# A change to a kernel

A Trainium2 kernel in raw Bass. Each change is traced through the code before it is run; then its result is given, and at the end why.

## The inputs

From the reference program:

~~~python
kernel_name = 'mk_decoder_preln_d2_seqx_r4_845cf4'
~~~

The reference program's inputs, by name, type and shape:

~~~text
x: float32 [8, 112, 512]
ctx_512: float32 [8, 375, 128]
L0_attn_Wq: float32 [512, 2048]
L0_attn_bq: float32 [2048]
L0_attn_Wk: float32 [512, 512]
L0_attn_bk: float32 [512]
L0_attn_Wv: float32 [512, 512]
L0_attn_bv: float32 [512]
L0_attn_Wo: float32 [2048, 512]
L0_attn_bo: float32 [512]
L0_attn_sinks: float32 [32]
L0_xattn_Wq: float32 [2048, 512]
L0_xattn_w_kc_q: float32 [16, 128, 384]
L0_xattn_w_kc_kv: float32 [16, 128, 128]
L0_xattn_W_qr: float32 [16, 384, 64]
L0_xattn_W_kr: float32 [16, 128, 64]
L0_xattn_Wo: float32 [512, 2048]
L0_ffn_w_fc: float32 [2048, 512]
L0_ffn_w_proj: float32 [512, 2048]
L1_attn_Wq: float32 [2048, 512]
L1_attn_Wk: float32 [512, 512]
L1_attn_Wv: float32 [512, 512]
L1_attn_Wo: float32 [512, 2048]
L1_xattn_Wq: float32 [512, 512]
L1_xattn_Wkv_expand: float32 [1024, 128]
L1_xattn_Wout: float32 [512, 512]
L1_ffn_Wg: float32 [2, 512, 8]
L1_ffn_bg: float32 [2, 8]
L1_ffn_Wup: float32 [6, 512, 256]
L1_ffn_bup: float32 [6, 256]
L1_ffn_Wsw: float32 [6, 256, 256]
L1_ffn_bsw: float32 [6, 256]
L1_ffn_Wdn: float32 [6, 256, 512]
L1_ffn_bdn: float32 [6, 512]
L1_ffn_Wsu: float32 [512, 512]
L1_ffn_bsu: float32 [512]
L1_ffn_Wsa: float32 [256, 256]
L1_ffn_bsa: float32 [256]
L1_ffn_Wsd: float32 [512, 512]
L1_ffn_bsd: float32 [512]
~~~

## The kernel

This version passes the check below. Parts that the changes do not touch are left out, as marked.

~~~python
from contextlib import ExitStack
from itertools import islice
import numpy as np
import concourse.bass as bass
from concourse import mybir
F = mybir.dt.float32
R = mybir.dt.float32r
A = mybir.AluOpType
ACT = mybir.ActivationFunctionType
AX = mybir.AxisListType
NB, S, D, L = 8, 112, 512, 375
T = NB * S
P, NT = 128, NB * S // 128
# ... lines 14 to 16 left out
EXPERTS = (6, 7, 0, 1, 2, 3, 4, 5)
# ... lines 18 to 29 left out
def stream_plan():
# ... lines 31 to 38 left out
    kinds += [("kv2", 0)] + [("q2", i) for i in range(2)] + [("o2", i) for i in range(2)]
# ... lines 40 to 53 left out
def build(nc, g):
# ... lines 55 to 60 left out
    first_up = piece["up", EXPERTS[0]][0]
    with ExitStack() as ctx:
# ... lines 63 to 161 left out
        RES = at("RES", [P, NT, D], F, rKV)
# ... lines 163 to 198 left out
        def upon(sem, *point):
            return handle(sem), value[sem, point] if live[0] else 1
# ... lines 201 to 238 left out
        def round_w(e, k):
            n = width(k)
            e.wait_ge(*upon(f"sp_stg{k % NSTG}", k))
            if cut_no[k] >= NHL:
                e.wait_ge(*upon(*freed[cuts[cut_no[k] - NHL]]))
            e.activation(slot(k)[:, 0, 0:n], stg[k % NSTG][:, 0:n], ACT.Copy).then_inc(*done("act_w", k))
# ... lines 245 to 262 left out
            e.tensor_scalar(dst, x[:, t, :], mv[:, k, 0:1], rs[:, k, 2:3], A.subtract, A.mult).then_inc(*done("dve_ln", tag, t, "xn"))
# ... lines 264 to 266 left out
        def ln_turn(e, tag, t, src, bank):
            e.wait_ge(*upon("dve_ln", tag, t, "xn"))
            turn4(e, src, bank).then_inc(*done("pe_ln", tag, t))
        def ln_hi(e, tag, t, bank):
            e.wait_ge(*upon("pe_ln", tag, t))
            e.activation(XTt(0, t), k4(bank), ACT.Copy).then_inc(*done("act_ln", tag, t, "hi"))
        def ln_lo(e, tag, t, bank):
            e.wait_ge(*upon("act_ln", tag, t, "hi"))
            e.tensor_tensor(XTt(1, t), k4(bank), XTt(0, t).bitcast(F), A.subtract).then_inc(*done("dve_ln", tag, t, "lo"))
# ... lines 276 to 278 left out
        def pe_proj0(e):
# ... lines 280 to 289 left out
            ln_turn(e, "x", 0, xn[0], 4)
            blank2(4)
            ln_turn(e, "x", 1, xn[1], 5)
# ... lines 293 to 296 left out
            for b in range(2):
                ln_turn(e, "x", 2 + b, xn[b], 6 + b)
                value0(e, b, 1)
            for vh in range(2):
# ... lines 301 to 303 left out
                ln_turn(e, "x", 4 + vh, xn[vh], 4 + vh)
            for u, (kind, i, half) in enumerate(units0):
# ... lines 306 to 320 left out
                if u == 0:
                    ln_turn(e, "x", 6, xn[0], 6)
# ... lines 323 to 338 left out
        def act_proj0(e):
# ... lines 340 to 343 left out
            ln_hi(e, "x", 0, 4)
            round_w(e, 0)
            ln_hi(e, "x", 1, 5)
            round_w(e, 1)
            ln_root(e, "x", 2)
            ln_root(e, "x", 3)
            ln_hi(e, "x", 2, 6)
            ln_hi(e, "x", 3, 7)
            round_w(e, 2)
            ln_root(e, "x", 4)
            ln_root(e, "x", 5)
            ln_hi(e, "x", 4, 4)
            round_w(e, 3)
            ln_root(e, "x", 6)
            ln_hi(e, "x", 5, 5)
            ln_hi(e, "x", 6, 6)
            for k in (4, 5, 6):
                round_w(e, k)
            for k in range(7, 15):
                round_w(e, k)
# ... lines 364 to 378 left out
        def dve_proj0(e):
# ... lines 380 to 401 left out
            ln_lo(e, "x", 0, 4)
            rest_w(e, 0)
            ln_lo(e, "x", 1, 5)
# ... lines 405 to 408 left out
            ln_lo(e, "x", 2, 6)
            ln_lo(e, "x", 3, 7)
# ... lines 411 to 418 left out
            ln_lo(e, "x", 4, 4)
# ... lines 420 to 422 left out
            ln_lo(e, "x", 5, 5)
# ... lines 424 to 426 left out
            ln_lo(e, "x", 6, 6)
# ... lines 428 to 482 left out
        def pe_att0(e):
            def scores(w):
                b, s = w // 2, w % 2
                for i in range(4):
                    e.wait_ge(*(upon("act_a0", "exp", 2 * w - 2 + i // 2) if w else upon("dve_p0", 16 + i // 2, i % 2)))
# ... lines 488 to 507 left out
            def turn(u):
                e.wait_ge(*upon("pool_a0", "p", u))
                e.wait_ge(*(upon("act_a0", "pt", u - 1) if u else upon("dve_v0", 5)))
# ... lines 511 to 513 left out
            def values(u):
                b, kvh = u // 4, 4 * (u // 2 % 2) + 2 * (u % 2)
                e.wait_ge(*upon("act_a0", "pt", u))
# ... lines 517 to 548 left out
        def act_att0(e):
            def turned(u):
# ... lines 551 to 553 left out
                e.activation(PT[u % 2][:, :, :].rearrange("p (i j) s -> p i j s", i=2), pairv(4),
                             ACT.Copy).then_inc(*done("act_a0", "pt", u))
            def power(u):
# ... lines 557 to 560 left out
                e.activation(Sk[k][:, :, :].rearrange("p (i j) s -> p i j s", i=2), unit0(u), ACT.Exp,
                             scale=0.125).then_inc(*done("act_a0", "exp", u))
# ... lines 563 to 569 left out
            for w in range(W0 + 2):
# ... lines 571 to 575 left out
                if w in (2, 3):
                    round_w(e, piece["o0", w - 1][0])
# ... lines 578 to 589 left out
        def dve_att0(e):
# ... lines 591 to 596 left out
            def sums(u):
                k = u % 4
                e.wait_ge(*upon("act_a0", "exp", u))
# ... lines 600 to 646 left out
        def pe_out(e, tag, kind, n, ln, rows, held, skip_last=False, lows=None, beside=None):
# ... lines 648 to 658 left out
            for t in range(NT):
# ... lines 660 to 673 left out
                if t:
                    ln_turn(e, ln, t - 1, rows(t - 1), t - 1)
            for c in (n - 3, n - 1):
                freed[piece[kind, c // 2][0]] = f"pe_{tag}", "t", NT - 1
            if not skip_last:
                ln_turn(e, ln, NT - 1, rows(NT - 1), NT - 1)
        def residual(e, tag, t, bank=None):
            e.wait_ge(*upon(f"pe_{tag}", "t", t))
            e.tensor_tensor(x[:, t, :], PS[:, t if bank is None else bank, :], x[:, t, :], A.add).then_inc(*done(f"dve_{tag}", "x", t))
            e.wait_ge(*upon(f"dve_{tag}", "x", t))
# ... lines 684 to 695 left out
        def act_o0(e):
            for c in range(12):
                o_hi(e, "o0", c + 4)
                if c % 2 and c < 10:
                    round_w(e, piece["o0", 0][0] + 3 + c // 2)
            key_hi(e, 0)
            for t in range(NT):
# ... lines 703 to 705 left out
                if t:
                    ln_hi(e, "lnx", t - 1, t - 1)
# ... lines 708 to 711 left out
            ln_hi(e, "lnx", NT - 1, NT - 1)
        def dve_o0(e):
            for c in range(12):
                o_lo(e, "o0", c + 4)
            for t in range(NT):
                residual(e, "o0", t)
                ln_front(e, "lnx", t, xn[t % 2][:, :], ("pe_ln", "lnx", t - 2) if t > 1 else None)
                if t:
                    ln_lo(e, "lnx", t - 1, t - 1)
# ... lines 721 to 724 left out
            ln_lo(e, "lnx", NT - 1, NT - 1)
# ... lines 726 to 812 left out
        def pe_q(e):
# ... lines 814 to 818 left out
            for st in range(2, 10):
# ... lines 820 to 824 left out
                for half in range(2):
                    if hp:
                        e.wait_ge(*upon("dve_q", "qr", hp - 1, half))
                    elif half:
# ... lines 829 to 831 left out
                    for kc in range(4):
                        if hp == 0 and half == 0 and kc == 2:
                            ln_turn(e, "lnx", NT - 1, xn[0], NT - 1)
# ... lines 835 to 955 left out
        def x_scores(e, u):
# ... lines 957 to 960 left out
            if u > 1:
                e.wait_ge(*upon("act_x", "exp", u - 2))
# ... lines 963 to 972 left out
        def pe_x(e):
            for st in range(UX + 4):
# ... lines 975 to 1000 left out
                if st == UX:
                    e.wait_ge(*upon("act_x", "exp", UX - 2))
                    value_of(e, 0)
                if st == UX + 2:
                    value_of(e, 1)
                    e.wait_ge(*upon("act_x", "exp", UX - 1))
                    e.wait_ge(*upon("act_mag", 15))
                    e.matmul(PS[:, 2, 0:16], C("ones"), gam[:, :, 8:16], start=True, stop=True).then_inc(*done("pe_thr"))
        def act_x(e):
            for st in range(UX + 3):
# ... lines 1011 to 1017 left out
                if st < UX:
# ... lines 1019 to 1025 left out
                    last.then_inc(*done("act_x", "exp", st))
                if st in (4, 10, 16):
                    round_w(e, piece["ox", st // 6][0])
# ... lines 1029 to 1040 left out
        def dve_x(e):
            for st in range(UX + 4):
                if 0 < st < UX:
                    x_largest(e, st)
                if 0 <= st - 1 < UX:
                    u = st - 1
                    k = u % 4
                    e.wait_ge(*upon("act_x", "exp", u))
# ... lines 1049 to 1071 left out
        def ox_hi(e, c, part=1):
# ... lines 1073 to 1075 left out
            elif part == 0:
# ... lines 1077 to 1084 left out
        def value_of(e, j):
# ... lines 1086 to 1089 left out
            elif j > 2:
# ... lines 1091 to 1219 left out
        def act_ox(e):
            round_w(e, first_ox + 3)
            for c in range(OX):
                if c < OX - 3:
                    round_w(e, first_ox + c + 4)
# ... lines 1225 to 1261 left out
        def pe_ffn(e):
            def turn(t, c4):
# ... lines 1264 to 1267 left out
                elif t == 0:
# ... lines 1269 to 1285 left out
            for st in range(NT + 2):
                f, p, r = at_step(st)
                for n in range(4):
                    if f is not None:
                        if n == 0:
                            e.wait_ge(*upon("dve_fq", "lo", f))
                        elif st == 0 and n in (1, 3):
# ... lines 1293 to 1306 left out
                    if r is not None and n == 2:
                        ln_turn(e, "lnf", r, xn[r % 2], 7)
# ... lines 1309 to 1312 left out
        def act_ffn(e):
# ... lines 1314 to 1318 left out
            for st in range(NT + 2):
                f, p, r = at_step(st)
                for n in range(4):
# ... lines 1322 to 1332 left out
                    if r is not None and n == 2:
                        ln_hi(e, "lnf", r, 7)
# ... lines 1335 to 1345 left out
                if st in (4, 5):
                    round_w(e, first_ox + OX + st - 3)
        def dve_ffn(e):
# ... lines 1349 to 1383 left out
                e.tensor_scalar(xn[k][:, :], x[:, t, :], mvl[:, k, 0:1], rsl[:, k, 2:3], A.subtract, A.mult).then_inc(*done("dve_ln", "lnf", t, "xn"))
            quant_scale(e, NT - 1)
            for st in range(NT + 2):
                f, p, r = at_step(st)
                for n in range(4):
# ... lines 1389 to 1395 left out
                    if r is not None and n == 2:
                        ln_lo(e, "lnf", r, 7)
# ... lines 1398 to 1440 left out
        def pe_proj1(e):
            for u in range(2, len(units1)):
                if u == 3:
                    ln_turn(e, "lnf", NT - 1, xn[0], 7)
# ... lines 1445 to 1458 left out
        def act_proj1(e):
            ln_hi(e, "lnf", NT - 1, 7)
            for k in range(piece["q1", 3][0], piece["o1", 1][0]):
                round_w(e, k)
            for vh in range(2):
# ... lines 1464 to 1466 left out
                round_w(e, piece["o1", 1 + vh][0])
        def dve_proj1(e):
            ln_lo(e, "lnf", NT - 1, 7)
# ... lines 1470 to 1492 left out
        def pe_att1(e):
            e.wait_ge(*upon("pool_p1", len(units1) - 1))
            e.wait_ge(*upon("act_v1", 1, 7))
            for st in range(U1 + 4):
# ... lines 1497 to 1507 left out
                if 0 <= st - 4 < U1:
                    u = st - 4
                    e.wait_ge(*upon("act_a1", "pt", u))
# ... lines 1511 to 1517 left out
        def turn8(e, tag, u):
            e.wait_ge(*upon(f"pool_{tag}", "p", u))
            if u:
                e.wait_ge(*upon(f"act_{tag}", "pt", u - 1))
# ... lines 1522 to 1524 left out
        def turned8(e, tag, u):
# ... lines 1526 to 1528 left out
            e.activation(PT[u % 2][:, :, :].rearrange("p (i j) s -> p i j s", i=2), pairv(4),
                         ACT.Copy).then_inc(*done(f"act_{tag}", "pt", u))
        def sum8(e, tag, u):
            k = u % 4
            e.wait_ge(*upon(f"act_{tag}", "exp", u))
# ... lines 1534 to 1540 left out
        def act_att1(e):
            for st in range(U1 + 4):
                if 0 <= st - 3 < U1:
                    turned8(e, "a1", st - 3)
                if st < U1:
                    k = st % 4
                    e.wait_ge(*upon("dve_a1", "sub", st))
                    e.activation(Sb[k][:, :, :], Sb[k][:, :, :], ACT.Exp, scale=128.0 ** -0.5).then_inc(*done("act_a1", "exp", st))
# ... lines 1549 to 1579 left out
        def act_o1(e):
            o1 = piece["o1", 0][0]
            for c in range(12):
                o_hi(e, "o1", c + 4)
                if c % 2 and c < 11:
                    round_w(e, o1 + c // 2 + 3)
# ... lines 1586 to 1592 left out
            e.activation(W2[:, 0, :], stg[k % NSTG][:, :], ACT.Copy).then_inc(*done("act_kv2"))
            for t in range(NT):
                if t == NT - 1:
                    round_w(e, o1 + 10)
                ln_root(e, "ln2", t)
                if t:
                    ln_hi(e, "ln2", t - 1, t - 1)
                if t == 1:
                    round_w(e, o1 + 9)
        def dve_o1(e):
            for c in range(12):
                o_lo(e, "o1", c + 4)
                if c == 6:
                    e.wait_ge(*upon("act_o1", "kc"))
                    e.tensor_tensor(KC[:, 1, :, :], kc_[:, :, :], KC[:, 0, :, :].bitcast(F), A.subtract).then_inc(*done("dve_o1", "kc"))
            for t in range(NT):
                residual(e, "o1", t)
                ln_front(e, "ln2", t, xn[t % 2][:, :], ("pe_ln", "ln2", t - 2) if t > 1 else None)
                if t:
                    ln_lo(e, "ln2", t - 1, t - 1)
        def pool_o1(e):
            o1 = piece["o1", 0][0]
            for k in range(o1 + 3, o1 + 8):
                rest_w(e, k)
            k = piece["kv2", 0][0]
            e.wait_ge(*upon("act_kv2"))
            e.tensor_tensor(W2[:, 1, :], stg[k % NSTG][:, :], W2[:, 0, :].bitcast(F), A.subtract).then_inc(*done("pool_kv2"))
            freed[k] = ("pool_kv2",)
            for k in range(o1 + 9, o1 + 11):
                rest_w(e, k)
        def query2(e, u, bank):
            half, i, e_ = u // 4, u // 2 % 2, u % 2
            k = piece["q2", i][0]
            if half == 0 and e_ == 0:
                has_w(e, k)
            project(e, slot(k), 128 * e_, half, bank).then_inc(*done("pe_q2", "q", u))
            if half and e_:
                freed[k] = "pe_q2", "q", u
        def query2_out(e, u, bank):
            half, i, e_ = u // 4, u // 2 % 2, u % 2
            e.wait_ge(*upon("pe_q2", "q", u))
            e.activation(Q2[:, 4 * half:4 * half + 4, 2 * i + e_, :], psv(bank), ACT.Copy).then_inc(*done("act_q2", u))
        def key2(e, c, half, bank):
            mm3(e, PS[:, bank, 0:HT], W2[:, 0, c * 128:(c + 1) * 128], W2[:, 1, c * 128:(c + 1) * 128],
                KC[:, 0, 4 * half:4 * half + 4, :], KC[:, 1, 4 * half:4 * half + 4, :], True, True).then_inc(*done("pe_q2", "k", c, half))
        def value2(e, b, bank):
            mm3(e, PS[0:S, bank, :], KC[:, 0, b, :], KC[:, 1, b, :], W2[:, 0, 512:1024], W2[:, 1, 512:1024], True,
                True).then_inc(*done("pe_q2", "v", b))
        def value2_out(e, b, bank):
            e.wait_ge(*upon("pe_q2", "v", b))
            e.tensor_copy(V2[:, b, :], PS[0:S, bank, :]).then_inc(*done("dve_q2", "v", b))
        K_BANK, Q_BANK = (7, 0, 1, 2), (7, 0, 1, 2)
        def pe_q2(e):
            e.wait_ge(*upon("pool_kv2"))
            e.wait_ge(*upon("dve_o1", "kc"))
            for c in range(4):
                if c:
                    e.wait_ge(*upon("dve_ln", "ln2", K_BANK[c], "lo"))
                key2(e, c, 0, K_BANK[c])
            for b in range(2):
                e.wait_ge(*upon("dve_ln", "ln2", 3 + b, "lo"))
                value2(e, b, 3 + b)
            for u in range(4):
                e.wait_ge(*upon("act_q2", "k", u))
                query2(e, u, Q_BANK[u])
                if u == 0:
                    ln_turn(e, "ln2", NT - 1, xn[0], NT - 1)
        def act_q2(e):
            for c in range(4):
                e.wait_ge(*upon("pe_q2", "k", c, 0))
                e.activation(K2[:, c, 0:HT], PS[:, K_BANK[c], 0:HT], ACT.Copy).then_inc(*done("act_q2", "k", c))
            query2_out(e, 0, Q_BANK[0])
            ln_hi(e, "ln2", NT - 1, NT - 1)
            query2_out(e, 1, Q_BANK[1])
            query2_out(e, 2, Q_BANK[2])
            query2_out(e, 3, Q_BANK[3])
        def dve_q2(e):
            value2_out(e, 0, 3)
            value2_out(e, 1, 4)
            ln_lo(e, "ln2", NT - 1, NT - 1)
# ... lines 1673 to 1678 stand in the diff
                    if w:
                        e.wait_ge(*upon("act_a2", "exp", 2 * w - 2 + i // 2))
                    e.matmul(PS[0:S, i, 0:HT], one[0:S, 0:S], maskR[:, :].unsqueeze(1).to_broadcast([S, 4, S]), start=True,
                             stop=True)
                for c in range(4):
                    for i in range(4):
                        p = slice(32 * i, 32 * i + 32)
                        last = e.matmul(PS[0:S, i, c * S:(c + 1) * S], Q2[p, w, c, :], K2[p, c, w * S:(w + 1) * S],
                                        start=False, stop=True, skip_group_check=True)
                        if c == 3:
                            last.then_inc(*done("pe_a2", "sc", w, i))
            def less(u):
                e.wait_ge(*upon("dve_a2", "mx", u))
                for i in range(2):
                    last = e.matmul(PS[0:S, 2 * (u % 2) + i, 0:HT], one[0:S, 0:S], r4(nmr[:, u % 4, 4 * i:4 * i + 4], S),
                                    start=False, stop=True, skip_group_check=True)
                last.then_inc(*done("pe_a2", "sub", u))
            def values(w):
                e.wait_ge(*upon("act_a2", "pt", 2 * w + 1))
                e.wait_ge(*(upon("dve_a2", "lo", w - 1) if w else upon("dve_ln", "ln2", NT - 1, "lo")))
                for c in range(4):
                    for i in range(4):
                        last = e.matmul(PS[32 * i:32 * i + 32, 6, c * S:(c + 1) * S],
                                        V2[:, w, 128 * c + 32 * i:128 * c + 32 * i + 32], PT[i // 2][:, 4 * (i % 2) + c, :],
                                        start=True, stop=True)
                last.then_inc(*done("pe_a2", "pv", w))
            def ahead(w):
                if w < 4:
                    if w:
                        e.wait_ge(*upon("dve_q2", "v" if w == 3 else "k", *((2,) if w == 3 else (w - 1, 1))))
                    else:
# ... lines 1710 to 1716 stand in the diff
                if w < 4:
                    e.wait_ge(*upon("act_q2", 4 + w))
                    key2(e, w, 1, FILL)
                elif w == 4:
                    e.wait_ge(*upon("dve_q2", "v", 3))
                    value2(e, 4, FILL)
                elif w < 8:
                    e.wait_ge(*upon("dve_o2", "x", w - 5))
                    value2(e, w, FILL)
            def behind(w):
                if w in (2, 3):
                    e.wait_ge(*upon("dve_q2", "k", w, 1))
                    value2(e, w, FILL)
            e.wait_ge(*upon("dve_q2", "v", 1))
            e.wait_ge(*upon("act_a2", "mask"))
            e.wait_ge(*upon("act_q2", 3))
            for w in range(NB + 2):
                if w == 4:
                    e.wait_ge(*upon("act_q2", 7))
# ... lines 1736 to 1746 stand in the diff
                if w > 1:
                    e.wait_ge(*upon("dve_q2", "v", w - 2))
                    values(w - 2)
                between(w)
                if w < NB:
                    less(2 * w + 1)
                if 0 < w <= NB:
                    turn8(e, "a2", 2 * w - 2)
                behind(w)
        def parts2(hl, w):
            return XT[:, hl, :, w * S:(w + 1) * S]
        def act_att2(e):
            def power(u):
                if u > 3:
                    e.wait_ge(*upon("pe_a2", "tr", u - 4))
                e.wait_ge(*upon("pe_a2", "sub", u))
                e.activation(Sb[u % 4][:, :, :].rearrange("p (i j) s -> p i j s", i=2), pairv(2 * (u % 2)), ACT.Exp,
                             scale=float(np.float32(1.0) / np.sqrt(np.float32(32.0)))).then_inc(*done("act_a2", "exp", u))
            def turned(u):
                if u > 1:
                    e.wait_ge(*upon("pe_a2", "pv", u // 2 - 1))
                e.wait_ge(*upon("pe_a2", "tr", u))
                e.activation(PT[u % 2][:, :, :].rearrange("p (i j) s -> p i j s", i=2), pairv(4),
                             ACT.Copy).then_inc(*done("act_a2", "pt", u))
            def hi(w):
                e.wait_ge(*upon("pe_a2", "pv", w))
                e.activation(parts2(0, w), psv(6), ACT.Copy).then_inc(*done("act_a2", "hi", w))
# ... lines 1774 to 1786 stand in the diff
                    power(2 * w)
                if w > 1:
                    hi(w - 2)
                if w < NB:
                    power(2 * w + 1)
                if 0 < w <= NB:
# ... lines 1793 to 1801 stand in the diff
                e.wait_ge(*upon("pe_a2", "sc", u // 2, 2 * (u % 2) + 1))
                e.tensor_reduce(nmr[:, k, :], pairv(2 * (u % 2)), AX.X, A.max, negate=True).then_inc(*done("dve_a2", "mx", u))
            for w in range(NB + 2):
                if 0 < w <= NB:
                    sum8(e, "a2", 2 * w - 1)
# ... lines 1807 to 1813 stand in the diff
                    e.wait_ge(*upon("pe_q2", "k", w, 1))
                    e.tensor_copy(K2[:, w, HT:2 * HT], PS[:, FILL, 0:HT]).then_inc(*done("dve_q2", "k", w, 1))
                elif w < 8:
                    value2_out(e, w, FILL)
                if w > 1:
# ... lines 1819 to 1827 stand in the diff
                    norm2(e, 2)
                if w < NB:
                    sum8(e, "a2", 2 * w)
                if w in (2, 3):
                    value2_out(e, w, FILL)
        def pool_att2(e):
            for w in range(NB + 1):
                if w:
                    share8(e, "a2", 2 * w - 1)
                if w < NB:
                    share8(e, "a2", 2 * w)
                if w in (1, 3):
                    rest_w(e, piece["o2", w // 2][0])
                if w == NB:
                    rest_w(e, first_up)
        def output2(e, t, bank):
            for c in range(4):
                k = piece["o2", c // 2][0]
                if t == 0 and c % 2 == 0:
                    has_w(e, k)
                s, o = slice(t * P, (t + 1) * P), c % 2 * 512
                last = mm3(e, PS[:, bank, :], XT[:, 0, c, s], XT[:, 1, c, s], slot(k)[:, 0, o:o + 512], slot(k)[:, 1, o:o + 512],
                           c == 0, c == 3)
            last.then_inc(*done("pe_o2", "t", t))
            if t == NT - 1:
                for i in range(2):
                    freed[piece["o2", i][0]] = "pe_o2", "t", t
        def stat(t):
            return ((q6[:, t, :], qmv[:, t, :], qrs[:, t, :]) if t < 4 else
                    (st6[:, t % 2, 0, :], mv[:, t % 2, :], rs[:, t % 2, :]) if t < 6 else (st6[:, 0, 1, :], mvl[:, 0, :], rsl[:, 0, :]))
        def stats2(e, t):
            s6, m, r = stat(t)
            e.bn_stats(s6, x[:, t, :]).then_inc(*done("dve_ln", "lne", t, "st"))
            e.wait_ge(*upon("dve_ln", "lne", t, "st"))
            e.bn_aggr(m, s6).then_inc(*done("dve_ln", "lne", t, "mv"))
        def norm2(e, t):
            s6, m, r = stat(t)
            e.wait_ge(*upon("act_ln", "lne", t, "root"))
            e.reciprocal(r[:, 2:3], r[:, 1:2]).then_inc(*done("dve_ln", "lne", t, "rstd"))
            e.wait_ge(*upon("dve_ln", "lne", t, "rstd"))
            e.tensor_scalar(RES[:, t, :], x[:, t, :], m[:, 0:1], r[:, 2:3], A.subtract, A.mult).then_inc(*done("dve_ln", "lne", t, "xn"))
        def root2(e, t):
            s6, m, r = stat(t)
# ... lines 1871 to 1903 stand in the diff
        def first_piece(G):
            return first_up + 24 * (G // 8)
        def up_piece(G):
            return first_piece(G) + max(3 * (G % 8) - 1, 0)
        def sw_piece(G):
            return first_piece(G) + max(3 * (G % 8), 1)
        def dn_piece(G):
            return first_piece(G) + min(3 * (G % 8) + 4, 23)
        def half_of(ap, h):
            return ap[..., h * HT:(h + 1) * HT]
        def sums(G, t):
            return (x if G > 7 else ACC)[:, t, :]
        def pe_moe(e):
            def up(G, h):
                k = up_piece(G)
                w = has_w(e, k) if h == 0 else slot(k)
                for ch in range(2):
                    if G:
                        e.wait_ge(*upon("dve_m", "pr", G - 1, h, ch))
                    for kc in range(4):
                        o = kc * 256 + ch * 128
                        last = mm3(e, PS[:, 2 * h + ch, 0:HT], w[:, 0, o:o + 128], w[:, 1, o:o + 128], half_of(XT[:, 0, kc, :], h),
                                   half_of(XT[:, 1, kc, :], h), kc == 0, kc == 3)
                    last.then_inc(*done("pe_m", "up", G, h, ch))
                freed[k] = "pe_m", "up", G, 1, 1
            def sw(G, h):
                k = sw_piece(G)
                w = has_w(e, k) if h == 0 else slot(k)
                e.wait_ge(*upon("dve_m", "h", G, h, 1))
                for ch in range(2):
                    if G or h:
                        e.wait_ge(*upon("act_m", "silu", G if h else G - 1, 1 - h, ch))
                    for kc in range(2):
                        o = kc * 256 + ch * 128
                        last = mm3(e, PS[:, 4 + ch, 0:HT], w[:, 0, o:o + 128], w[:, 1, o:o + 128], half_of(Hh[:, 0, kc, :], h),
                                   half_of(Hh[:, 1, kc, :], h), kc == 0, kc == 1)
                    last.then_inc(*done("pe_m", "sw", G, h, ch))
                freed[k] = "pe_m", "sw", G, 1, 1
            def dn(G, tiles):
                k = dn_piece(G)
                w = has_w(e, k) if 0 in tiles else slot(k)
                for t in tiles:
                    s = slice(t * P, (t + 1) * P)
                    if t == 0 or t == 3:
                        e.wait_ge(*upon("dve_m", "p", G, t // 3, 1))
                    if t > 1:
                        e.wait_ge(*upon("dve_m", "sum", G, t - 2))
                    elif G % 8:
                        e.wait_ge(*upon("dve_m", "sum", G - 1, 6 - t))
                        if G % 8 == 1:
                            e.wait_ge(*upon("act_g", "wT", G // 8, 1))
                    else:
                        e.wait_ge(*upon("dve_g", "gt", G // 8))
                    for ch in range(2):
                        last = mm3(e, PS[:, 6 + t % 2, :], Ph[G % 2][:, 0, ch, s], Ph[G % 2][:, 1, ch, s],
                                   w[:, 0, ch * 512:(ch + 1) * 512], w[:, 1, ch * 512:(ch + 1) * 512], ch == 0,
                                   ch == 1 and G % 8 != 1)
                    if G == 1 and t == 0:
                        e.wait_ge(*upon("dve_g", "bias3"))
                    if G % 8 == 1:
                        last = e.matmul(PS[:, 6 + t % 2, :], wT[:, s], bias3[:, :], start=False, stop=True)
                    last.then_inc(*done("pe_m", "dn", G, t))
                freed[k] = "pe_m", "dn", G, 6
            def logits(it, half):
                if it:
                    e.wait_ge(*upon("dve_m", "sum", 7, 6))
                else:
                    e.wait_ge(*upon("sp_sml"))
                for c in range(2):
                    for kc in range(4):
                        o = it * 32 + kc * 8
                        last = e.matmul(PS[32 * kc:32 * kc + 8, 6 + half, 0:HT], M("wg")[:, o:o + 8],
                                        half_of(XT[:, c, kc, :], half).bitcast(F), start=c == 0, stop=c == 1)
                last.then_inc(*done("pe_g", "rows", it, half))
            def logits_turn(it):
                for half in range(2):
                    e.wait_ge(*upon("act_g", "rows", it, half))
                for t in range(NT):
                    last = tr(e, PS[:, 6 + t // 4, t % 4 * P:t % 4 * P + P], lg[:, :, :].rearrange("p a c -> p (a c)")[:, t * P:(t + 1) * P], P)
                last.then_inc(*done("pe_g", "logits", it))
            def spread(it):
                e.wait_ge(*upon("act_g", "again", it))
                e.wait_ge(*upon("dve_m", "sum", 8 * it, 6))
                for t in range(NT):
                    last = tr(e, PS[0:24, 6 + t // 4, t % 4 * P:t % 4 * P + P], gw3[:, t, :].bitcast(F), P)
                    if t % 4 == 3 or t == NT - 1:
                        last.then_inc(*done("pe_g", "wT", it, t // 4))
            def turn(t):
                e.wait_ge(*upon("dve_m", "sum", 7, t))
                if t > 1:
                    e.wait_ge(*upon("dve_ln", "lnm", t - 2, "lo"))
                else:
                    e.wait_ge(*upon("act_m", "silu", 7, 1, t))
                turn4(e, ACC[:, t, :], 4 + t % 2).then_inc(*done("pe_ln", "lnm", t))
# ... lines 1998 to 2004 stand in the diff
                if G == 8:
                    turn(NT - 1)
                    logits(1, 0)
                    e.wait_ge(*upon("dve_ln", "lnm", NT - 1, "lo"))
                if G % 8 == 2:
                    spread(G // 8)
                up(G, 1)
                sw(G, 0)
                if G % 8:
                    dn(G - 1, range(3))
                else:
                    logits(G // 8, 1)
                sw(G, 1)
                if G % 8 == 0:
                    logits_turn(G // 8)
                else:
                    dn(G - 1, range(3, NT))
                if G % 8 == 7:
                    for t in range(NT):
                        dn(G, [t])
                        if G == 7 and t:
                            turn(t - 1)
                if G == 7:
                    e.wait_ge(*upon("dve_ln", "lnm", 3, "lo"))
        def act_moe(e):
            def up(G, h):
                n = EXPERTS[G % 8]
                for ch in range(2):
                    if G:
                        e.wait_ge(*upon("pe_m", "sw", G - 1, h, 1))
                    e.wait_ge(*upon("pe_m", "up", G, h, ch))
                    e.activation(half_of(Hh[:, 0, ch, :], h), PS[:, 2 * h + ch, 0:HT], ACT.Identity,
                                 bias=M("bup")[:, 2 * n + ch:2 * n + ch + 1], scale=1.0).then_inc(*done("act_m", "h", G, h, ch))
            def sw(G, h):
                n = EXPERTS[G % 8]
                for ch in range(2):
                    e.wait_ge(*upon("pe_m", "sw", G, h, ch))
                    e.activation(GG[h][:, ch, :], PS[:, 4 + ch, 0:HT], ACT.Silu, bias=M("bsw")[:, 2 * n + ch:2 * n + ch + 1],
                                 scale=1.0).then_inc(*done("act_m", "silu", G, h, ch))
                for ch in range(2):
                    if G > 1:
                        e.wait_ge(*upon("pe_m", "dn", G - 2, 6))
                    e.wait_ge(*upon("dve_m", "pr", G, h, ch))
                    e.activation(half_of(Ph[G % 2][:, 0, ch, :], h), PR[h][:, ch, :], ACT.Copy).then_inc(*done("act_m", "p", G, h, ch))
            def next_w(k):
                if k + 3 < len(order):
                    round_w(e, k + 3)
            def hi(t):
                e.wait_ge(*upon("pe_ln", "lnm", t))
                e.activation(XTt(0, t), k4(4 + t % 2), ACT.Copy).then_inc(*done("act_ln", "lnm", t, "hi"))
            for G in range(16):
                up(G, 0)
                if G == 0:
                    ln_hi(e, "lne", NT - 1, 4)
                if G == 8:
                    hi(NT - 1)
                if G % 8 == 2:
                    for j in range(2):
                        n = (4, 3)[j] * P
                        e.wait_ge(*upon("pe_g", "wT", G // 8, j))
                        e.activation(wT[:, j * 512:j * 512 + n], PS[0:24, 6 + j, 0:n], ACT.Copy).then_inc(*done("act_g", "wT", G // 8, j))
                up(G, 1)
                if G == 0:
                    e.wait_ge(*upon("sp_again", 1))
                    e.activation(bias3[:, :], M("bdn", 24), ACT.Copy).then_inc(*done("act_g", "bias"))
                next_w(up_piece(G))
                sw(G, 0)
                if G % 8 == 0:
                    for half in range(2):
                        e.wait_ge(*upon("pe_g", "rows", G // 8, half))
                        e.activation(lg[:, half, :], PS[:, 6 + half, 0:HT], ACT.Copy).then_inc(*done("act_g", "rows", G // 8, half))
                sw(G, 1)
                next_w(sw_piece(G))
                if G % 8 == 1:
                    e.wait_ge(*upon("dve_g", "gw", G // 8))
                    e.activation(gw3[:, :, 0:8], gw[:, :, :], ACT.Copy).then_inc(*done("act_g", "first", G // 8))
                if G % 8:
                    next_w(dn_piece(G - 1))
                if G % 8 == 1:
                    e.wait_ge(*upon("pool_g", "rest", G // 8))
# ... lines 2085 to 2087 left out
                else:
                    e.wait_ge(*upon("dve_g", "sub", G // 8))
                    e.activation(gw[:, :, :], gw[:, :, :], ACT.Exp).then_inc(*done("act_g", "exp", G // 8))
# ... lines 2091 to 2095 left out
        def dve_moe(e):
            def gate(it, part):
# ... lines 2098 to 2109 left out
                if part == 2:
# ... lines 2111 to 2113 left out
                    e.wait_ge(*upon("act_g", "exp", it))
# ... lines 2115 to 2158 left out
            def add(G, tiles):
                for t in tiles:
                    n, out = EXPERTS[G % 8], sums(G, t)
                    e.wait_ge(*upon("pe_m", "dn", G, t))
                    if G == 0:
                        e.tensor_tensor(out, PS[:, 6, :] if t % 2 == 0 else PS[:, 7, :], RES[:, t, :], A.add).then_inc(*done("dve_m", "sum", G, t))
# ... lines 2165 to 2176 left out
                e.tensor_tensor(XTt(1, t), k4(4 + t % 2), XTt(0, t).bitcast(F), A.subtract).then_inc(*done("dve_ln", "lnm", t, "lo"))
# ... lines 2178 to 2188 left out
            for G in range(16):
                up(G, 0)
                if G == 0:
                    ln_lo(e, "lne", NT - 1, 4)
# ... lines 2193 to 2220 left out
        def pool_moe(e):
# ... lines 2222 to 2224 left out
            for G in range(16):
# ... lines 2226 to 2234 left out
                if G == 1:
                    for t in range(NT):
                        e.wait_ge(*upon("dve_ln", "lne", t, "xn"))
                        e.tensor_tensor(x[:, t, :], x[:, t, :], RES[:, t, :], A.add).then_inc(*done("pool_m", "x", t))
# ... lines 2239 to 2329 left out
        def vector(e):
            for stage in (dve_proj0, dve_att0, dve_o0, dve_q, dve_x, dve_ox, dve_ffn, dve_proj1, dve_att1, dve_o1, dve_q2,
                          dve_att2, dve_o2, dve_moe):
# ... lines 2333 to 2389 left out
def lay_out(I):
# ... lines 2391 to 2433 left out
    q2, o2 = I["L1_xattn_Wq"].T, I["L1_xattn_Wout"].T.reshape(4, 128, 512)
    for i in range(2):
        put("q2", i, kmajor(q2[:, 256 * i:256 * i + 256]))
        put("o2", i, o2[2 * i:2 * i + 2].transpose(1, 0, 2).reshape(128, 1024))
# ... lines 2438 to 2481 left out
~~~

## The check

Each version is built for the chip and then run in the instruction-level simulator with its race detector on. The run must end, and the outputs must be finite and agree with the reference within bounds. A version can fail by a data race, a semaphore race, a deadlock, NaN or inf, wrong values, a read of memory that it has not written, or a refusal by the build. The simulator fills memory that was never written with NaN and refuses most reads of bytes that still belong to an earlier tile. The race detector takes semaphore waits and drains, with what follows from them, as order. Queue order serves between TensorE's matmuls and transposes, except in the row-tile case below; on another engine it does not order a compute instruction's write after an earlier compute instruction's read, whatever the distance. It also counts as data races, when nothing orders them, two engines on one PSUM bank and 32-partition quadrant, reads included; two matmuls from different row tiles of one tiling mode into one bank and quadrant; and two Pool instructions in which different Q7 cores both read or both write the same 16 partitions, the cores being counted from each operand's start partition. A wait on an engine's compute instruction covers its earlier compute instructions. Most reads of SBUF or PSUM bytes last written under another tensor's name are refused, padding included.

## Change 1, to the kernel above

~~~diff
--- before.py
+++ after.py
@@ -1673,6 +1673,7 @@
         def pool_q2(e):
             pass
         FILL = 7
+        O2_BANK, LN_BANK = (FILL, FILL, FILL, 0, 2, 3, FILL), (0, 1, 4, 5, 2, 3)
         def pe_att2(e):
             def scores(w):
                 for i in range(4):
@@ -1710,7 +1711,7 @@
                         e.wait_ge(*upon("act_q2", 1))
                         e.wait_ge(*upon("dve_ln", "ln2", NT - 1, "lo"))
                     query2(e, 4 + w, FILL)
-                elif 4 < w < 9:
+                elif 4 < w < 8:
                     e.wait_ge(*upon("dve_q2", "v", w - 1))
                     output2(e, w - 5, FILL)
             def between(w):
@@ -1736,11 +1737,23 @@
                     e.wait_ge(*upon("dve_q2", "k", 3, 1))
                 if w < NB:
                     scores(w)
+                if w == NB:
+                    e.wait_ge(*upon("act_a2", "exp", 2 * NB - 2))
+                    e.wait_ge(*upon("dve_a2", "lo", 4))
+                    output2(e, 3, O2_BANK[3])
+                if w > NB:
+                    e.wait_ge(*upon("dve_o2", "x", 3))
+                    for t in range(2):
+                        ln_turn(e, "lne", t, RES[:, t, :], LN_BANK[t])
                 if w > 1:
                     turn8(e, "a2", 2 * w - 3)
+                if w == NB:
+                    e.wait_ge(*upon("act_a2", "exp", 2 * NB - 1))
+                    e.wait_ge(*upon("dve_a2", "lo", 5))
+                    output2(e, 4, O2_BANK[4])
                 if w > NB:
-                    for t in range(2):
-                        ln_turn(e, "lne", t, RES[:, t, :], t)
+                    e.wait_ge(*upon("dve_a2", "lo", 6))
+                    output2(e, 5, O2_BANK[5])
                 ahead(w)
                 if w < NB:
                     less(2 * w)
@@ -1774,13 +1787,14 @@
             e.wait_ge(*upon("pe_ln", "ln2", NT - 1))
             e.activation(maskR[:, :], C("mask1", S), ACT.Copy).then_inc(*done("act_a2", "mask"))
             for w in range(NB + 2):
+                if w > NB:
+                    for t in range(2):
+                        ln_hi(e, "lne", t, LN_BANK[t])
                 if w > 1:
                     turned(2 * w - 3)
                 if w == NB:
                     for t in range(3):
                         root2(e, t)
-                elif w > NB:
-                    ln_hi(e, "lne", 0, 0)
                 if w < 4:
                     query2_out(e, 4 + w, FILL)
                 if w < NB:
@@ -1793,9 +1807,10 @@
                     turned(2 * w - 2)
                 if w in (1, 3):
                     round_w(e, piece["o2", w // 2][0])
+                if w == NB - 1:
+                    round_w(e, first_up)
                 if w == NB:
                     root2(e, 3)
-                    round_w(e, first_up)
         def dve_att2(e):
             def largest(u):
                 k = u % 4
@@ -1807,7 +1822,17 @@
                 if w < NB:
                     largest(2 * w)
                 if 4 < w < 9:
-                    residual(e, "o2", w - 5, FILL)
+                    residual(e, "o2", w - 5, O2_BANK[w - 5])
+                if w == NB:
+                    norm2(e, 0)
+                    norm2(e, 1)
+                    residual(e, "o2", 4, O2_BANK[4])
+                if w > NB:
+                    residual(e, "o2", 5, O2_BANK[5])
+                    stats2(e, 4)
+                    for t in range(2):
+                        ln_lo(e, "lne", t, LN_BANK[t])
+                    norm2(e, 3)
                 if w < NB:
                     largest(2 * w + 1)
                 if w < 4:
@@ -1819,9 +1844,6 @@
                     e.wait_ge(*upon("act_a2", "hi", w - 2))
                     e.tensor_tensor(parts2(1, w - 2), psv(6), parts2(0, w - 2).bitcast(F),
                                     A.subtract).then_inc(*done("dve_a2", "lo", w - 2))
-                if w == NB:
-                    norm2(e, 0)
-                    norm2(e, 1)
                 if 4 < w < 9:
                     stats2(e, w - 5)
                 if w == NB:
@@ -1871,33 +1893,35 @@
             e.wait_ge(*upon("dve_ln", "lne", t, "mv"))
             e.activation(r[:, 1:2], m[:, 1:2], ACT.Sqrt, bias=eps[:, 0:1], scale=1.0).then_inc(*done("act_ln", "lne", t, "root"))
         def pe_o2(e):
-            for t in range(4, NT):
-                e.wait_ge(*upon("dve_a2", "lo", NB - 1 if t == NT - 1 else t + 1))
-                if t == 4:
-                    e.wait_ge(*upon("act_a2", "pt", 2 * NB - 1))
-                output2(e, t, t)
-                ln_turn(e, "lne", t - 2, RES[:, t - 2, :], t - 2)
-            ln_turn(e, "lne", 5, RES[:, 5, :], 5)
+            e.wait_ge(*upon("act_a2", "pt", 2 * NB - 1))
+            for t in range(2, 4):
+                ln_turn(e, "lne", t, RES[:, t, :], LN_BANK[t])
+            e.wait_ge(*upon("dve_a2", "lo", NB - 1))
+            output2(e, NT - 1, O2_BANK[NT - 1])
+            e.wait_ge(*upon("dve_o2", "x", 5))
+            for t in range(4, 6):
+                ln_turn(e, "lne", t, RES[:, t, :], LN_BANK[t])
             e.wait_ge(*upon("dve_ln", "lne", 3, "lo"))
         def act_o2(e):
-            ln_hi(e, "lne", 1, 1)
+            root2(e, 4)
             for t in range(2, NT - 1):
-                if t < 5:
-                    root2(e, t + 2)
-                ln_hi(e, "lne", t, t)
+                if t % 2 == 0:
+                    root2(e, 5 + t // 4)
+                ln_hi(e, "lne", t, LN_BANK[t])
                 if t == 3:
                     for k in (1, 2):
                         round_w(e, first_up + k)
         def dve_o2(e):
-            ln_lo(e, "lne", 0, 0)
-            norm2(e, 3)
-            ln_lo(e, "lne", 1, 1)
-            for t in range(4, NT):
-                residual(e, "o2", t)
-                stats2(e, t)
-                ln_lo(e, "lne", t - 2, t - 2)
-                norm2(e, t)
-            ln_lo(e, "lne", 5, 5)
+            stats2(e, 5)
+            norm2(e, 4)
+            ln_lo(e, "lne", 2, LN_BANK[2])
+            norm2(e, 5)
+            ln_lo(e, "lne", 3, LN_BANK[3])
+            residual(e, "o2", 6, O2_BANK[6])
+            stats2(e, 6)
+            ln_lo(e, "lne", 4, LN_BANK[4])
+            norm2(e, 6)
+            ln_lo(e, "lne", 5, LN_BANK[5])
         def pool_o2(e):
             for k in (1, 2):
                 rest_w(e, first_up + k)
@@ -1998,7 +2022,7 @@
             for G in range(16):
                 up(G, 0)
                 if G == 0:
-                    e.wait_ge(*upon("dve_ln", "lne", 4, "lo"))
+                    e.wait_ge(*upon("dve_ln", "lne", 5, "lo"))
                     ln_turn(e, "lne", NT - 1, RES[:, NT - 1, :], 4)
                     logits(0, 0)
                     e.wait_ge(*upon("dve_ln", "lne", NT - 1, "lo"))
~~~

### Trace

1. The diff, in order.
 - New tables: `O2_BANK` = (7,7,7,0,2,3,7) and `LN_BANK` = (0,1,4,5,2,3).
 - `ahead`: `output2` in bank 7 now runs only for w = 5..7.
 - PE main loop: `output2(3)` in bank 0 and `output2(4)` in bank 2 at w=8; turns 0 and 1 into banks 0 and 1, then `output2(5)` in bank 3, at w=9.
 - ACT loop: `ln_hi` 0 and 1 at the head of w=9; `round_w(first_up)` moves from w=8 to w=7.
 - DVE loop: residual banks from the table; `norm2(0)`, `norm2(1)` earlier; residuals 4 and 5, `stats2(4)`, `ln_lo` 0 and 1, and `norm2(3)` added.
 - `pe_o2`, `act_o2`, `dve_o2` rewritten for the remainder.
 - `pe_moe`: the wait before turn 6 changes from lo 4 to lo 5.

2. Are the table indices sound? `output2` and `residual` use t = 0..6, seven entries. `LN_BANK` is indexed 0..5, six entries, and tile 6 keeps literal bank 4. All reads remain 512-column single-bank operands on engines that may read PSUM.

3. Does `output2` read finished XT columns? Tile t spans 128t..128t+127 and batch w spans 112w..112w+111.
 - Tile 3 is 384..511; batch 4 ends at 559, and the wait is lo 4.
 - Tile 4 is 512..639; batch 5 ends at 671, and the wait is lo 5.
 - Tile 5 is 640..767; batch 6 ends at 783, and the wait is lo 6.
 - Tile 6 is 768..895; batch 7 ends at 895, and the wait is lo `NB - 1` = 7.
 Each lo follows its hi through `upon("act_a2", "hi", w - 2)`, so both halves exist.

4. Banks 0 to 3 on the first reuse. Scores of w=7 fill banks 0..3; exp 14 reads `pairv(0)` (0,1) and exp 15 reads `pairv(2)` (2,3). `output2(3)` waits for exp 14 and `output2(4)` for exp 15. The max reads precede `less`, which waits for mx, hence precede the exps. `output2(5)` in bank 3 comes after the exp 15 wait. Bank 1 for turn 1 is free after exp 14. These waits also separate the score row tiles from the full-height writes. No conflict here.

5. Second reuse. Turn 0 overwrites bank 0, read by residual 3; the PE waits for `"dve_o2", "x", 3` first. Turns 4 and 5 overwrite banks 2 and 3, read by residuals 4 and 5; the wait is x 5. Turns 2 and 3 take banks 4 and 5 after pt 15, the last attention copy out of them. `output2(6)` takes bank 7, whose last readers are residual 2 and `value2_out(7)`: x 3 covers the former, and `"dve_q2", "v", 7` before `values(7)` covers the latter. The dropped v 7 wait was for FILL; output 3 is no longer there.

6. Could the XT overwrite by the norm race with the output matmuls? `ln_hi(t)` waits for the turn of t, which the PE issues after `output2(t)`. The Trainium skill's TensorE page states that matmuls complete in program order, and a wait covers earlier instructions. Tightest case: `ln_hi(5)` writes columns 640..767 after `output2(5)`; `output2(6)` reads only from 768. `hi(7)` writes 784..895. The lo half follows hi. Disjoint or ordered.

7. Deadlock trace at w=8.
 - PE: `output2(3)` (needs exp 14, lo 4), turn 13 (pool p 13, pt 12), `output2(4)` (exp 15, lo 5), values 6 (pt 13, lo 5), turn 14.
 - ACT: turned 13, roots 0..2, hi 6, turned 14, root 3.
 - DVE: sum 15, residual 3, norms 0 and 1, residual 4, lo 6, stats 3, norm 2.
 exp 15 was issued by ACT at w=7 and lo 5 by DVE at w=7. Norm 0 needs root 0, after turned 13, after PE turn 13: available. Root 2 needs stats 2, from DVE w=7. Residual 4 stands before lo 6 but nothing in its chain needs lo 6. Root 3 needs stats 3, which needs hi 6, issued earlier on ACT. No cycle.

8. At w=9, PE: turns 0 and 1 (xn 0, 1), turn 15 (p 15, pt 14), output 5 (lo 6), values 7 (pt 15, lo 6). ACT: hi 0, hi 1 of the norm, turned 15, hi 7. DVE: residual 5, stats 4, ln_lo 0, 1, norm 3, lo 7. Residual 5 needs turn 15, which needs sum 15 through the pool and pt 14, both from w=8. lo 7 needs hi 7, which needs values 7. It proceeds.

9. Final stage. PE: turn 2, turn 3 (xn 3 from w=9), lo 7, output 6, x 5, turns 4 and 5. ACT: root 4, root 5, hi 2, hi 3, the two roundings, root 6, hi 4, hi 5. `5 + t // 4` gives 5 at t=2 and 6 at t=4. DVE: stats 5, norm 4, lo 2, norm 5, lo 3, residual 6, stats 6, lo 4, norm 6, lo 5. Root 5 meets stats 5, issued first. Root 6 precedes hi 4 and needs stats 6, which stands before `ln_lo(4)`. Turn 4 needs xn 4, turn 5 needs xn 5, both before residual 6. All seven tiles get exactly one residual, stats, root and norm.

10. Statistics buffers: tiles 0..3 use q6/qmv/qrs rows, 4 and 5 rows 0 and 1 of mv and rs, 6 uses `mvl`. All distinct, so interleaving `stats2(5)` before `norm2(4)` destroys nothing. `residual` waits on its own x, and `stats2`/`norm2` wait between dependent instructions, as the Trainium skill's VectorE page requires for same-engine reads.

11. Is RES written earlier over something live? `norm2(0)`, `norm2(1)` now precede values 6 being known complete, and `norm2(3)` precedes values 7. RES lies at `rKV`; the places of V2 and K2 are left out. K2 is finished, since residual 3 follows PE output 3, after all scores. If V2 began at the same base, RES tile t would cover V2 batch t (2048 bytes each), so tiles 0, 1 and 3 would touch finished batches. The printed lines show no overlap with a live batch; some risk remains.

12. `round_w(first_up)` at w=7: its wait takes `freed[...]`, whose index rests on omitted lines. q2 pieces are freed by u = 7 in `ahead(3)`, and o2 pieces are rounded at w=1 and 3 with rests issued by Pool then. The old place already preceded `output2(6)`, so it could not depend on o2 being freed. Pool still takes the rest at w=8.

13. Hand-over to MoE. `up(0,0)` writes banks 0,1 after lo 3, which covers lo 0 and 1, and reads columns 0..447, within tiles 0..3. Turn 6 in bank 4 now waits for lo 5, covering bank 4 (tile 2) and banks 2,3 (tiles 4,5) before `up(0,1)`. Logits use bank 6 after lo 7 and bank 7 after lne 6 lo, which follows residual 6. `sw(0,0)` in bank 5 follows tile 3's lo.

14. No fault is met on the printed lines. The riskiest new access is turn 4 or 5 overwriting banks 2 and 3 after the residuals; `e.wait_ge(*upon("dve_o2", "x", 5))` closes it. What remains open is the placement behind RES and the ring for `first_up`. The forecast is a pass.

Verdict before the run: it passes the check (chance of passing: 82 in 100).

### Result

The version passed the check. It also gave the right result on a Trainium2 chip.

## Why change 1 passed

A near version deadlocked:

~~~text
DeadlockException: Deadlock detected!
simulate(): machine quiescent with 22 timeline(s) still parked — deadlock:
  core 0 I-12737: parked on SemWait { wait: SyncWait { sync_type: semaphore, id: 154, ant_name: Some("dve_ln"), wait_mode: sem_ge_imm, wait_value: Some(170), wait_reg: None }, receive_overhead_ns: 8 }
  core 0 I-15764: parked on SemWait { wait: SyncWait { sync_type: semaphore, id: 204, ant_name: Some("act_ln"), wait_mode: sem_ge_imm, wait_value: Some(67), wait_reg: None }, receive_overhead_ns: 7 }
[cut]
~~~

From that version to this one:

~~~diff
--- before.py
+++ after.py
@@ -1906,6 +1906,6 @@
             root2(e, 4)
             for t in range(2, NT - 1):
-                if t < 4:
-                    root2(e, t + 3)
+                if t % 2 == 0:
+                    root2(e, 5 + t // 4)
                 ln_hi(e, "lne", t, LN_BANK[t])
                 if t == 3:
~~~

The easiest place to break is the order of `root2(e, 6)` on the scalar engine against the new `dve_o2`. The vector queue runs `ln_lo(e, "lne", 3, LN_BANK[3])`, then `residual(e, "o2", 6, O2_BANK[6])`, then `stats2(e, 6)`. `root2` waits for that tile's `"mv"`, and `ln_lo` waits for that tile's `"hi"`. Root 6 must therefore stand after `ln_hi` of tile 3 on the scalar queue.

The line `root2(e, 5 + t // 4)` under `if t % 2 == 0:` gives root 5 at t=2 and root 6 at t=4, after hi 3 and before hi 4. Stats 6 needs nothing later than hi 3 from this scalar tail, so both queues advance.

The near version ran `root2(e, t + 3)` for t < 4, putting root 6 at t=3, ahead of hi 3. Root 6 then waited for mv 6, behind lo 3 on the vector queue, while lo 3 waited for hi 3, behind root 6. The message shows waits on `dve_ln` at 170 and `act_ln` at 67; likely these are root 6 and lo 3, though it names neither instruction. The deciding rule comes from the code: a queue stopped at a wait issues nothing behind it, so two crossed waits close a cycle.

The trace in hindsight. The forecast was right. Step 9 decided it: it set out the scalar order with root 6 after hi 3 and the vector order with stats 6 after lo 3 and before `ln_lo(4)`. It did not state the hi 3 to lo 3 wait that makes that order necessary, and step 14 chose the bank 2 and 3 overwrite as the main risk instead.

Step 11 rested on a guess about where V2 lies, and step 12 on the left-out lines that give the index into `freed`. The pass settles both doubts only as to the outcome: neither the RES writes nor the earlier `round_w(first_up)` produced a fault. It does not confirm the guessed layout.

To carry over. When a software-pipelined tail is reordered on two engines, write both queues side by side and check that each cross-engine wait points to work not queued behind the instruction that it blocks. Here a root moved one tile earlier closed a cycle through the previous tile's hi and lo.
